# A change to a kernel

A Trainium2 kernel in raw Bass. Each change is traced through the code before it is run; then its result is given, and at the end why.

## The inputs

From the reference program:

~~~python
kernel_name = 'mk_adaln_attn_ffn_d1_seqx_r8_ec3b6a'
~~~

The reference program's inputs, by name, type and shape:

~~~text
x: float32 [8, 128, 256]
cond_2048: float32 [8, 256]
L0_cond_coupling: float32 [256, 256]
L0_cond_bias: float32 [256]
L0_attn_qkv: float32 [256, 768]
L0_attn_o_proj: float32 [256, 256]
L0_attn_gamma: float32 [256]
L0_attn_beta: float32 [256]
L0_cond2_Wq: float32 [16, 128, 8]
L0_cond2_Wk: float32 [16, 128, 8]
L0_cond2_Wv: float32 [16, 128, 8]
L0_cond2_Wo: float32 [128, 128]
L0_ffn_w_gate_up: float32 [2048, 256]
L0_ffn_w_down: float32 [256, 1024]
~~~

## The kernel

This version passes the check below.

~~~python
from contextlib import ExitStack
import concourse.bass as bass
from concourse import mybir
P = 128
B, T, N = 8, 128, 256
NC = N // P
COLS = NC * B
TOK = B * T
HALF = 512
INTER = 1024
NJ = INTER // P
HEADS, DK = 16, 8
DT = 0.01
EPS_P = 0.08
ALPHA, BETA, CLAMP = 0.7, 0.8, 20.0
P_SHIFT = ALPHA / BETA
E2 = 0.5 * DT * EPS_P
LN_EPS = 1e-5
NEG = -1e30
UNROLL = 8
MASKED = -3e38
STEP = [0.5 * DT, 0.5 * DT, DT, DT / 6.0]
LINEAR = [0.5 * DT, 0.5 * DT, DT, 1.0 / 3.0 + DT / 6.0]
CUBIC = [0.5 * DT / 3.0, 0.5 * DT / 3.0, DT / 3.0, DT / 18.0]
ALU = mybir.AluOpType
ACT = mybir.ActivationFunctionType
F32 = mybir.dt.float32
F16 = mybir.dt.float16
U32 = mybir.dt.uint32
AX_X = mybir.AxisListType.X
EXPONENT = 0x7F800000
def fhn_attention_ffn(nc, x_feat, x_tok, cond_feat, cond_row, coupling_t, bias, wq_t, wk_t, wv_t,
                      wo, gamma, beta, wq2_t, wk2_t, wv2_t, wo2, w_gate_up_t, w_down_t, out):
    with ExitStack() as ctx:
        def sb(name, shape, dt=F32):
            return ctx.enter_context(nc.sbuf_tensor(name, shape, dt))
        def sem(name):
            return ctx.enter_context(nc.semaphore(name))
        psum = ctx.enter_context(nc.psum_tensor("psum", [P, 8, HALF], F32))
        hid = sb("hid", [P, NJ, TOK])
        shared = hid[:, :, :].rearrange("p (a h) n -> p a (h n)", h=2)
        xf = shared[:, 0, :].rearrange("p (t c) -> p t c", c=COLS)
        qtok = shared[:, 1, :].rearrange("p (b n) -> p b n", b=B)
        xn = shared[:, 2, :].rearrange("p (b n) -> p b n", b=B)
        z = shared[:, 3, :].rearrange("p (c n) -> p c n", c=NC)
        xt = sb("xt", [P, B, N])
        cf = sb("cf", [P, COLS])
        ct = sb("ct", [P, NC, N])
        bias_sb = sb("bias_sb", [P, NC])
        wqt = sb("wqt", [P, NC, N])
        wkt = sb("wkt", [P, NC, N])
        wvt = sb("wvt", [P, NC, N])
        wo_sb = sb("wo_sb", [P, NC, N])
        gam = sb("gam", [P, NC])
        bet = sb("bet", [P, NC])
        hm = sb("hm", [P, B, N])
        wq2 = sb("wq2", [DK, P])
        wk2 = sb("wk2", [DK, P])
        wv2 = sb("wv2", [P, P])
        wo2_sb = sb("wo2_sb", [P, P])
        wgu = sb("wgu", [P, NC, 2 * INTER])
        wd = sb("wd", [P, NJ, N])
        ident = sb("ident", [P, P])
        causal = sb("causal", [P, T])
        cmax = sb("cmax", [P, 1])
        ones_row = sb("ones_row", [1, P])
        call = sb("call", [1, 1])
        cclip = sb("cclip", [1, 1])
        cpow = sb("cpow", [1, 2])
        cscale = sb("cscale", [P, 2])
        cscaled = sb("cscaled", [P, NC, N])
        c_hi = sb("c_hi", [P, NC, N], F16)
        c_lo = sb("c_lo", [P, NC, N], F16)
        gain = sb("gain", [P, 4])
        bias_d = sb("bias_d", [P, NC])
        drive = sb("drive", [P, T + 1, COLS])
        q = sb("q", [P, 4, COLS])
        qc = sb("qc", [P, COLS])
        p1 = sb("p1", [P, COLS])
        pu = sb("pu", [P, COLS])
        ps_ = sb("ps_", [P, COLS])
        p2 = sb("p2", [P, COLS])
        p3 = sb("p3", [P, COLS])
        p4 = sb("p4", [P, COLS])
        y = sb("y", [P, 4, COLS])
        g = sb("g", [P, 4, COLS])
        bq = sb("bq", [P, COLS])
        gp = sb("gp", [P, COLS])
        w = sb("w", [P, 4, COLS])
        drive_now = sb("drive_now", [P, COLS])
        r3 = sb("r3", [P, COLS])
        v1 = sb("v1", [P, COLS])
        v2 = sb("v2", [P, COLS])
        v3 = sb("v3", [P, COLS])
        s1 = sb("s1", [P, COLS])
        s2 = sb("s2", [P, COLS])
        u = sb("u", [P, 4, COLS])
        base = sb("base", [P, 4, COLS])
        th = psum[:, 2, 0:COLS]
        th_hi = sb("th_hi", [P, COLS], F16)
        th_lo = sb("th_lo", [P, COLS], F16)
        trace = sb("trace", [P, T, COLS])
        wqk = sb("wqk", [P, NC, N])
        wvo = sb("wvo", [P, NC, N])
        resid = sb("resid", [P, B, N])
        stats = sb("stats", [P, B, 6])
        mv = sb("mv", [P, B, 2])
        vare = sb("vare", [P, B])
        std = sb("std", [P, B])
        rstd = sb("rstd", [P, B])
        xnt = sb("xnt", [P, NC, TOK])
        vo = sb("vo", [P, B, N])
        sm = sb("sm", [P, B, T])
        nmax = sb("nmax", [P, B])
        ex = sb("ex", [P, B, T])
        rsum = sb("rsum", [P, B])
        rinv = sb("rinv", [P, B])
        ext = sb("ext", [P, B, T])
        x1 = sb("x1", [P, B, N])
        a2 = sb("a2", [P, P])
        wvo2 = sb("wvo2", [P, P])
        km = sb("km", [P, B, N])
        x1h = sb("x1h", [P, B, N])
        z2 = sb("z2", [P, B, N])
        vo2 = sb("vo2", [P, B, NC, P])
        sm2 = sb("sm2", [P, 2, NC, N])
        max2 = sb("max2", [P, B, NC])
        nmax2 = sb("nmax2", [P, B, NC])
        ex2 = sb("ex2", [P, 2, NC, N])
        sum2 = sb("sum2", [P, B, NC])
        inv2 = sb("inv2", [P, B, NC])
        r2 = sb("r2", [P, B, NC])
        ext2 = sb("ext2", [P, 2, NC, N])
        ht = xnt
        sg = sb("sg", [P, 2, HALF])
        yout = xt
        ct_in = sem("ct_in")
        cond_in = sem("cond_in")
        bias_in = sem("bias_in")
        xf_in = sem("xf_in")
        attn_in = sem("attn_in")
        xt_in = sem("xt_in")
        hm_in = sem("hm_in")
        w2_in = sem("w2_in")
        ffn_in = sem("ffn_in")
        zeroed = sem("zeroed")
        consts = sem("consts")
        cmax_done = sem("cmax_done")
        ones_done = sem("ones_done")
        cmax_row = sem("cmax_row")
        cpow_all = sem("cpow_all")
        cprep = sem("cprep")
        c_split = sem("c_split")
        bias_done = sem("bias_done")
        drive_done = sem("drive_done")
        gain_done = sem("gain_done")
        q_ready = [sem(f"q_ready{s}") for s in range(4)]
        clip_ready = sem("clip_ready")
        pu_ready = sem("pu_ready")
        hi_ready = [sem(f"hi_ready{s}") for s in range(4)]
        tanh_ready = [sem(f"tanh_ready{s}") for s in range(4)]
        lo_ready = [sem(f"lo_ready{s}") for s in range(4)]
        coupled = [sem(f"coupled{s}") for s in range(4)]
        w_ready = [sem(f"w_ready{s}") for s in range(4)]
        u_ready = [sem(f"u_ready{s}") for s in range(4)]
        base_ready = [sem(f"base_ready{s}") for s in range(4)]
        p_ready = [sem(f"p_ready{s}") for s in range(4)]
        gp_ready = sem("gp_ready")
        bq_ready = sem("bq_ready")
        drive_fed = sem("drive_fed")
        saved = sem("saved")
        folded = sem("folded")
        folded_out = sem("folded_out")
        km_done = sem("km_done")
        tq_ready = sem("tq_ready")
        tq_copied = sem("tq_copied")
        resid_done = sem("resid_done")
        stats_done = sem("stats_done")
        mv_done = sem("mv_done")
        var_done = sem("var_done")
        std_done = sem("std_done")
        rstd_done = sem("rstd_done")
        xn_done = sem("xn_done")
        xnt_psum = sem("xnt_psum")
        xnt_dve = sem("xnt_dve")
        xnt_act = sem("xnt_act")
        z_psum = sem("z_psum")
        z_dve = sem("z_dve")
        z_act = sem("z_act")
        vo_psum = sem("vo_psum")
        vo_dve = sem("vo_dve")
        vo_act = sem("vo_act")
        s_psum = sem("s_psum")
        sm_done = sem("sm_done")
        nmax_done = sem("nmax_done")
        ex_done = sem("ex_done")
        rinv_done = sem("rinv_done")
        ext_psum = sem("ext_psum")
        ext_dve = sem("ext_dve")
        ext_act = sem("ext_act")
        o_psum = sem("o_psum")
        x1_done = sem("x1_done")
        x1h_done = sem("x1h_done")
        z2_psum = sem("z2_psum")
        z2_dve = sem("z2_dve")
        z2_act = sem("z2_act")
        vo2_psum = sem("vo2_psum")
        vo2_dve = sem("vo2_dve")
        vo2_act = sem("vo2_act")
        s2_psum = sem("s2_psum")
        sm2_done = sem("sm2_done")
        nmax2_done = sem("nmax2_done")
        ex2_done = sem("ex2_done")
        inv2_done = sem("inv2_done")
        r2_done = sem("r2_done")
        ext2_psum = sem("ext2_psum")
        ext2_done = sem("ext2_done")
        h_psum = sem("h_psum")
        h_done = sem("h_done")
        gu_psum = sem("gu_psum")
        silu_done = sem("silu_done")
        hid_done = sem("hid_done")
        y_psum = sem("y_psum")
        y_done = sem("y_done")
        out_done = sem("out_done")
        block = ctx.enter_context(nc.Block())
        @block.sync
        def _(sp):
            sp.dma_start(ct[:, :, :], coupling_t).then_inc(ct_in, 16)
            sp.dma_start(cf[:, :], cond_feat).then_inc(cond_in, 16)
            sp.dma_start(bias_sb[:, :], bias).then_inc(bias_in, 16)
            sp.dma_start(xf[:, :, :], x_feat).then_inc(xf_in, 16)
            for dst, src in ((wqt, wq_t), (wkt, wk_t), (wvt, wv_t), (wo_sb, wo)):
                sp.dma_start(dst[:, :, :], src).then_inc(attn_in, 16)
            for dst, src in ((gam, gamma), (bet, beta)):
                sp.dma_start(dst[:, :], src).then_inc(attn_in, 16)
            sp.dma_start(wq2[:, :], wq2_t).then_inc(w2_in, 16)
            sp.dma_start(wk2[:, :], wk2_t).then_inc(w2_in, 16)
            sp.dma_start(wo2_sb[:, :], wo2).then_inc(w2_in, 16)
            for h in range(HEADS):
                sp.dma_start(wv2[h * DK:(h + 1) * DK, :], wv2_t).then_inc(w2_in, 16)
            sp.dma_start(hm[:, :, :].rearrange("p b n -> p (b n)"),
                         cond_row.partition_broadcast(P)).then_inc(hm_in, 16)
            sp.dma_start(xt[:, :, :], x_tok).then_inc(xt_in, 16)
            sp.dma_start(wgu[:, :, :], w_gate_up_t).then_inc(ffn_in, 16)
            sp.dma_start(wd[:, :, :], w_down_t).then_inc(ffn_in, 16)
            for b in range(B):
                sp.wait_ge(y_done, b + 1)
                sp.dma_start(out[b, :, :], yout[:, b, :]).then_inc(out_done, 16)
            sp.wait_ge(out_done, 16 * B)
        @block.gpsimd
        def _(pool):
            nc.gpsimd.memset(ident[:, :], 0.0).then_inc(zeroed, 1)
            nc.gpsimd.memset(causal[:, :], 0.0).then_inc(zeroed, 1)
            nc.gpsimd.memset(ones_row[:, :], 1.0).then_inc(ones_done, 1)
            pool.wait_ge(zeroed, 2)
            nc.gpsimd.affine_select(out=ident[:, :], in_=ident[:, :], compare_op=ALU.not_equal, fill=1.0,
                                    base=0, pattern=[[-1, P]], channel_multiplier=1).then_inc(consts, 1)
            nc.gpsimd.affine_select(out=causal[:, :], in_=causal[:, :], compare_op=ALU.is_ge, fill=MASKED,
                                    base=0, pattern=[[-1, T]], channel_multiplier=1).then_inc(consts, 1)
            pool.wait_ge(hm_in, 16)
            nc.gpsimd.tensor_scalar(km[:, :, :], hm[:, :, :], -1.0, 1.0, ALU.mult, ALU.add).then_inc(km_done, 1)
            pool.wait_ge(km_done, 1)
            nc.gpsimd.tensor_scalar(km[:, :, :], km[:, :, :], NEG, 1.0, ALU.mult, ALU.mult).then_inc(km_done, 1)
            pool.sem_inc(saved, 1)
            nc.gpsimd.memset(drive[:, T, :], 0.0).then_inc(drive_done, 1)
            pool.wait_ge(drive_done, 3)
            nc.gpsimd.tensor_copy(drive_now[:, :], drive[:, 0, :]).then_inc(drive_fed, 1)
            with pool.Fori(0, T) as t:
                pool.wait_ge(bq_ready, t + 1)
                nc.gpsimd.tensor_copy(drive_now[:, :], drive[:, bass.ds(t + 1, 1), :].rearrange("p a c -> p (a c)"))\
                    .then_inc(drive_fed, 1)
                pool.wait_ge(clip_ready, t + 2)
                nc.gpsimd.tensor_copy(trace[:, bass.ds(t, 1), :].rearrange("p a c -> p (a c)"),
                                      qc[:, :]).then_inc(saved, 1)
            pool.wait_ge(xt_in, 16)
            for i in range(4):
                pool.wait_ge(tq_copied, i + 1)
                nc.gpsimd.tensor_tensor(resid[:, 2 * i:2 * i + 2, :], xt[:, 2 * i:2 * i + 2, :],
                                        qtok[:, 2 * i:2 * i + 2, :], ALU.add).then_inc(resid_done, 1)
        @block.scalar
        def _(act):
            act.wait_ge(xf_in, 16)
            act.wait_ge(bias_done, 2)
            for c in range(NC):
                nc.scalar.activation(drive[:, 0:T, c * B:(c + 1) * B], xf[:, :, c * B:(c + 1) * B],
                                     ACT.Identity, bias=bias_d[:, c:c + 1],
                                     scale=0.5 * DT).then_inc(drive_done, 1)
            with act.Fori(0, T, UNROLL) as t0:
                count = [act.snap(t0 + k) for k in range(1, UNROLL + 1)]
                for now in count:
                    for s in range(4):
                        act.wait_ge(q_ready[s], now)
                        nc.scalar.activation(th_hi[:, :], q[:, s, :], ACT.Tanh).then_inc(hi_ready[s], 1)
                        nc.scalar.activation(th, q[:, s, :], ACT.Tanh).then_inc(tanh_ready[s], 1)
            for i in range(4):
                act.wait_ge(tq_ready, i + 1)
                nc.scalar.activation(qtok[:, 2 * i:2 * i + 2, :].rearrange("p a n -> p (a n)"),
                                     psum[:, i, :], ACT.Copy).then_inc(tq_copied, 1)
            act.wait_ge(var_done, 1)
            nc.scalar.activation(std[:, :], vare[:, :], ACT.Sqrt).then_inc(std_done, 1)
            act.wait_ge(attn_in, 16 * 6)
            for i in range(2):
                act.wait_ge(xnt_psum, i + 1)
                nc.scalar.activation(xnt[:, 1, i * HALF:(i + 1) * HALF], psum[:, 6 + i, :], ACT.Identity,
                                     bias=bet[:, 1:2], scale=gam[:, 1:2]).then_inc(xnt_act, 1)
            for i in range(2):
                act.wait_ge(z_psum, 2 * i + 2)
                nc.scalar.activation(z[:, 1, i * HALF:(i + 1) * HALF], psum[:, 2 + i, :],
                                     ACT.Copy).then_inc(z_act, 1)
            for i in range(2):
                act.wait_ge(vo_psum, 2 * i + 2)
                nc.scalar.activation(vo[:, 4 * i + 2:4 * i + 4, :].rearrange("p a n -> p (a n)"),
                                     psum[:, 5 + 2 * i, :], ACT.Copy).then_inc(vo_act, 1)
            for b in range(B):
                act.wait_ge(nmax_done, b // 4 + 1)
                nc.scalar.activation(ex[:, b, :], sm[:, b, :], ACT.Exp, bias=nmax[:, b:b + 1],
                                     accum_out=rsum[:, b:b + 1]).then_inc(ex_done, 1)
            act.wait_ge(ext_psum, 2)
            nc.scalar.activation(ext[:, 4:8, :].rearrange("p a n -> p (a n)"), psum[:, 3, :],
                                 ACT.Copy).then_inc(ext_act, 1)
            for i in range(4):
                act.wait_ge(z2_psum, i + 1)
                nc.scalar.activation(z2[:, 2 * i:2 * i + 2, :].rearrange("p a n -> p (a n)"),
                                     psum[:, i, :], ACT.Copy).then_inc(z2_act, 1)
            for i in range(4):
                act.wait_ge(vo2_psum, i + 1)
                nc.scalar.activation(vo2[:, 2 * i:2 * i + 2, :, :].rearrange("p a c n -> p (a c n)"),
                                     psum[:, 4 + i, :], ACT.Copy).then_inc(vo2_act, 1)
            for b in range(B):
                act.wait_ge(nmax2_done, b + 1)
                if b >= 2:
                    act.wait_ge(ext2_psum, b - 1)
                for c in range(NC):
                    nc.scalar.activation(ex2[:, b % 2, c, :], sm2[:, b % 2, c, :], ACT.Exp,
                                         bias=nmax2[:, b, c:c + 1],
                                         accum_out=sum2[:, b, c:c + 1]).then_inc(ex2_done, 1)
            for n in range(2 * NJ):
                act.wait_ge(gu_psum, n + 1)
                if n >= 2:
                    act.wait_ge(hid_done, n - 1)
                nc.scalar.activation(sg[:, n % 2, :], psum[:, 4 + 2 * (n % 2), :], ACT.Silu).then_inc(silu_done, 1)
        @block.vector
        def _(dve):
            stt = nc.vector.scalar_tensor_tensor
            dve.wait_ge(ct_in, 16)
            nc.vector.reduce_max(cmax[:, :], ct[:, :, :].rearrange("p c n -> p (c n)"), AX_X,
                                 apply_absolute_value=True).then_inc(cmax_done, 1)
            dve.wait_ge(bias_in, 16)
            nc.vector.tensor_scalar(bias_d[:, :], bias_sb[:, :], -P_SHIFT, 0.5 * DT, ALU.add,
                                    ALU.mult).then_inc(bias_done, 2)
            dve.wait_ge(cmax_row, 1)
            nc.vector.reduce_max(call[:, :], psum[0:1, 3, 0:P], AX_X).then_inc(cprep, 1)
            dve.wait_ge(cprep, 1)
            nc.vector.tensor_scalar(cclip[:, :], call[:, :], 2.0 ** -100, None, ALU.max).then_inc(cprep, 1)
            dve.wait_ge(cprep, 2)
            nc.vector.tensor_scalar(cpow[:, 0:1].bitcast(U32), cclip[:, :].bitcast(U32), EXPONENT, None,
                                    ALU.bitwise_and).then_inc(cprep, 1)
            nc.vector.tensor_scalar(cpow[:, 1:2].bitcast(U32), cclip[:, :].bitcast(U32), EXPONENT, EXPONENT,
                                    ALU.bitwise_and, ALU.bitwise_xor).then_inc(cprep, 1)
            dve.wait_ge(cpow_all, 1)
            nc.vector.tensor_copy(cscale[:, :], psum[:, 4, 0:2]).then_inc(cprep, 1)
            dve.wait_ge(cprep, 5)
            nc.vector.tensor_scalar(cscaled[:, :, :], ct[:, :, :], cscale[:, 1:2], 2.0 ** 12, ALU.mult,
                                    ALU.mult).then_inc(cprep, 1)
            for s in range(4):
                nc.vector.tensor_scalar(gain[:, s:s + 1], cscale[:, 0:1], STEP[s] * 2.0 ** -13, None,
                                        ALU.mult).then_inc(gain_done, 1)
            dve.wait_ge(cprep, 6)
            nc.vector.tensor_copy(c_hi[:, :, :], cscaled[:, :, :]).then_inc(cprep, 1)
            dve.wait_ge(cprep, 7)
            nc.vector.tensor_tensor(c_lo[:, :, :], cscaled[:, :, :], c_hi[:, :, :],
                                    ALU.subtract).then_inc(c_split, 1)
            dve.wait_ge(cond_in, 16)
            nc.vector.tensor_scalar(p1[:, :], cf[:, :], -P_SHIFT, None, ALU.add).then_inc(p_ready[0], 1)
            nc.vector.tensor_copy(qc[:, :], cf[:, :]).then_inc(clip_ready, 1)
            dve.sem_inc(pu_ready, 1)
            nc.vector.tensor_copy(q[:, 0, :], cf[:, :]).then_inc(q_ready[0], 1)
            dve.wait_ge(gain_done, 4)
            dve.wait_ge(drive_fed, 1)
            def axpy(dst, a, scalar, b, op1=ALU.add):
                return stt(out=dst, in0=a, scalar=scalar, in1=b, op0=ALU.mult, op1=op1)
            def square(s, qs):
                return stt(out=w[:, s, :], in0=qs, scalar=CUBIC[s], in1=qs, op0=ALU.mult,
                           op1=ALU.mult).then_inc(w_ready[s], 1)
            def cubic(s, qs, now):
                dve.wait_ge(w_ready[s], now)
                stt(out=u[:, s, :], in0=w[:, s, :], scalar=LINEAR[s], in1=qs, op0=ALU.subtract,
                    op1=ALU.mult).then_inc(u_ready[s], 1)
            def split_tanh(s, now):
                dve.wait_ge(tanh_ready[s], now)
                nc.vector.tensor_tensor(th_lo[:, :], th, th_hi[:, :], ALU.subtract).then_inc(lo_ready[s], 1)
            def sum_base(s, now):
                dve.wait_ge(u_ready[s], now)
                axpy(base[:, s, :], g[:, s, :], 1.0 / 3.0 if s == 3 else 1.0, u[:, s, :],
                     ALU.subtract).then_inc(base_ready[s], 1)
            def add_coupling(s, now):
                dve.wait_ge(coupled[s], now)
                stt(out=q[:, (s + 1) % 4, :].rearrange("p (c b) -> p c b", c=NC), in0=psum[:, 0:NC, 0:B],
                    scalar=gain[:, s:s + 1], in1=base[:, s, :].rearrange("p (c b) -> p c b", c=NC),
                    op0=ALU.mult, op1=ALU.add).then_inc(q_ready[(s + 1) % 4], 1)
            def stage_one_inputs(now):
                dve.wait_ge(p_ready[0], now)
                axpy(gp[:, :], p1[:, :], -0.5 * DT, drive_now[:, :]).then_inc(gp_ready, 1)
                dve.wait_ge(clip_ready, now)
                square(0, qc[:, :])
                dve.wait_ge(gp_ready, now)
                nc.vector.tensor_tensor(g[:, 0, :], gp[:, :], qc[:, :], ALU.add)
            with dve.Fori(0, T, UNROLL) as t0:
                count = [dve.snap(t0 + k) for k in range(1, UNROLL + 2)]
                for now, after in zip(count, count[1:]):
                    stage_one_inputs(now)
                    split_tanh(0, now)
                    cubic(0, qc[:, :], now)
                    axpy(y[:, 0, :], p1[:, :], -BETA, qc[:, :])
                    sum_base(0, now)
                    dve.wait_ge(base_ready[0], now)
                    nc.vector.tensor_tensor(bq[:, :], qc[:, :], drive_now[:, :], ALU.add).then_inc(bq_ready, 1)
                    add_coupling(0, now)
                    axpy(p2[:, :], y[:, 0, :], E2, p1[:, :])
                    dve.wait_ge(q_ready[1], now)
                    square(1, q[:, 1, :])
                    axpy(g[:, 1, :], y[:, 0, :], -0.5 * DT * E2, g[:, 0, :])
                    axpy(v1[:, :], qc[:, :], -2.0, bq[:, :])
                    cubic(1, q[:, 1, :], now)
                    split_tanh(1, now)
                    axpy(y[:, 1, :], p2[:, :], -BETA, q[:, 1, :])
                    sum_base(1, now)
                    axpy(r3[:, :], bq[:, :], 2.0, qc[:, :], ALU.subtract)
                    dve.wait_ge(base_ready[1], now)
                    nc.vector.tensor_tensor(v2[:, :], v1[:, :], q[:, 1, :], ALU.add)
                    add_coupling(1, now)
                    axpy(p3[:, :], y[:, 1, :], E2, p1[:, :]).then_inc(p_ready[2], 1)
                    dve.wait_ge(q_ready[2], now)
                    square(2, q[:, 2, :])
                    axpy(s1[:, :], y[:, 1, :], 2.0, y[:, 0, :])
                    dve.wait_ge(p_ready[2], now)
                    axpy(g[:, 2, :], p3[:, :], -DT, r3[:, :])
                    cubic(2, q[:, 2, :], now)
                    split_tanh(2, now)
                    dve.wait_ge(drive_fed, after)
                    axpy(y[:, 2, :], p3[:, :], -BETA, q[:, 2, :])
                    sum_base(2, now)
                    dve.wait_ge(base_ready[2], now)
                    axpy(v3[:, :], q[:, 2, :], 2.0, v2[:, :])
                    add_coupling(2, now)
                    axpy(s2[:, :], y[:, 2, :], 2.0, s1[:, :])
                    axpy(p4[:, :], y[:, 2, :], 2.0 * E2, p1[:, :]).then_inc(p_ready[3], 1)
                    dve.wait_ge(q_ready[3], now)
                    square(3, q[:, 3, :])
                    dve.wait_ge(p_ready[3], now)
                    axpy(g[:, 3, :], p4[:, :], -0.5 * DT, v3[:, :])
                    cubic(3, q[:, 3, :], now)
                    split_tanh(3, now)
                    axpy(ps_[:, :], s2[:, :], DT * EPS_P / 6.0, p1[:, :])
                    dve.wait_ge(saved, now)
                    axpy(y[:, 3, :], p4[:, :], -BETA, q[:, 3, :])
                    sum_base(3, now)
                    dve.wait_ge(base_ready[3], now)
                    axpy(pu[:, :], y[:, 3, :], DT * EPS_P / 6.0, ps_[:, :]).then_inc(pu_ready, 1)
                    add_coupling(3, now)
                    dve.wait_ge(pu_ready, after)
                    nc.vector.tensor_scalar(p1[:, :], pu[:, :], -CLAMP - P_SHIFT, CLAMP - P_SHIFT, ALU.max,
                                            ALU.min).then_inc(p_ready[0], 1)
                    dve.wait_ge(q_ready[0], after)
                    nc.vector.tensor_scalar(qc[:, :], q[:, 0, :], -CLAMP, CLAMP, ALU.max,
                                            ALU.min).then_inc(clip_ready, 1)
            dve.wait_ge(folded, 1)
            nc.vector.tensor_copy(wqk[:, :, :].rearrange("p c n -> p (c n)"), psum[:, 4, :]).then_inc(folded_out, 1)
            nc.vector.tensor_copy(wvo[:, :, :].rearrange("p c n -> p (c n)"), psum[:, 5, :]).then_inc(folded_out, 1)
            nc.vector.tensor_scalar(a2[:, :], psum[:, 6, 0:P], DK ** -0.5, None, ALU.mult)
            nc.vector.tensor_copy(wvo2[:, :], psum[:, 6, P:2 * P]).then_inc(folded_out, 1)
            for b in range(B):
                dve.wait_ge(tq_copied, b // 2 + 1)
                nc.vector.bn_stats(stats[:, b, :], qtok[:, b, :]).then_inc(stats_done, 1)
            for b in range(B):
                dve.wait_ge(stats_done, b + 1)
                nc.vector.bn_aggr(mv[:, b, :], stats[:, b, :]).then_inc(mv_done, 1)
            dve.wait_ge(mv_done, B)
            nc.vector.tensor_scalar(vare[:, :], mv[:, :, 1], LN_EPS, None, ALU.add).then_inc(var_done, 1)
            dve.wait_ge(std_done, 1)
            nc.vector.reciprocal(rstd[:, :], std[:, :]).then_inc(rstd_done, 1)
            dve.wait_ge(rstd_done, 1)
            for b in range(B):
                nc.vector.tensor_scalar(xn[:, b, :], qtok[:, b, :], mv[:, b, 0:1], rstd[:, b:b + 1],
                                        ALU.subtract, ALU.mult).then_inc(xn_done, 1)
            dve.wait_ge(attn_in, 16 * 6)
            for i in range(2):
                dve.wait_ge(xnt_psum, i + 1)
                nc.vector.tensor_scalar(xnt[:, 0, i * HALF:(i + 1) * HALF], psum[:, 4 + i, :], gam[:, 0:1],
                                        bet[:, 0:1], ALU.mult, ALU.add).then_inc(xnt_dve, 1)
            for i in range(2):
                dve.wait_ge(z_psum, 2 * i + 1)
                nc.vector.tensor_copy(z[:, 0, i * HALF:(i + 1) * HALF], psum[:, i, :]).then_inc(z_dve, 1)
            for i in range(2):
                dve.wait_ge(vo_psum, 2 * i + 1)
                nc.vector.tensor_copy(vo[:, 4 * i:4 * i + 2, :].rearrange("p a n -> p (a n)"),
                                      psum[:, 4 + 2 * i, :]).then_inc(vo_dve, 1)
            dve.wait_ge(consts, 2)
            for i in range(2):
                dve.wait_ge(s_psum, i + 1)
                stt(out=sm[:, 4 * i:4 * i + 4, :], in0=psum[:, i, :].rearrange("p (a n) -> p a n", a=4),
                    scalar=float(N) ** -0.5, in1=causal[:, None, :].to_broadcast([P, 4, T]), op0=ALU.mult,
                    op1=ALU.add).then_inc(sm_done, 1)
                dve.wait_ge(sm_done, i + 1)
                nc.vector.tensor_reduce(nmax[:, 4 * i:4 * i + 4], sm[:, 4 * i:4 * i + 4, :], AX_X, ALU.max,
                                        negate=True).then_inc(nmax_done, 1)
            dve.wait_ge(ex_done, B)
            nc.vector.reciprocal(rinv[:, :], rsum[:, :]).then_inc(rinv_done, 1)
            dve.wait_ge(ext_psum, 1)
            nc.vector.tensor_copy(ext[:, 0:4, :].rearrange("p a n -> p (a n)"), psum[:, 2, :]).then_inc(ext_dve, 1)
            dve.wait_ge(rinv_done, 1)
            dve.wait_ge(resid_done, 4)
            for b in range(B):
                dve.wait_ge(o_psum, b // 2 + 1)
                stt(out=x1[:, b, :], in0=psum[:, 4 + b // 2, (b % 2) * N:(b % 2 + 1) * N], scalar=rinv[:, b:b + 1],
                    in1=resid[:, b, :], op0=ALU.mult, op1=ALU.add).then_inc(x1_done, 1)
            dve.wait_ge(hm_in, 16)
            for b in range(B):
                dve.wait_ge(x1_done, b + 1)
                nc.vector.tensor_tensor(x1h[:, b, :], x1[:, b, :], hm[:, b, :], ALU.mult).then_inc(x1h_done, 1)
            dve.wait_ge(km_done, 2)
            def masked_max(b):
                dve.wait_ge(s2_psum, b + 1)
                if b >= 2:
                    dve.wait_ge(ex2_done, 2 * (b - 1))
                for c in range(NC):
                    nc.vector.tensor_tensor_reduce(out=sm2[:, b % 2, c, :], in0=psum[:, b % 2, c * N:(c + 1) * N],
                                                   in1=km[:, b, :], scale=1.0, scalar=MASKED, op0=ALU.add,
                                                   op1=ALU.max, accum_out=max2[:, b, c:c + 1]).then_inc(sm2_done, 1)
                dve.wait_ge(sm2_done, 2 * (b + 1))
                nc.vector.tensor_scalar(nmax2[:, b, :], max2[:, b, :], -1.0, None, ALU.mult).then_inc(nmax2_done, 1)
            def turned(b):
                dve.wait_ge(ext2_psum, b + 1)
                nc.vector.tensor_copy(ext2[:, b % 2, :, :].rearrange("p c n -> p (c n)"),
                                      psum[:, 2, :]).then_inc(ext2_done, 1)
                nc.vector.reciprocal(inv2[:, b, :], sum2[:, b, :]).then_inc(inv2_done, 1)
                dve.wait_ge(inv2_done, b + 1)
                nc.vector.tensor_tensor(r2[:, b, :], inv2[:, b, :],
                                        cf[:, :].rearrange("p (c b) -> p b c", c=NC)[:, b, :],
                                        ALU.mult).then_inc(r2_done, 1)
            def weighed(b):
                dve.wait_ge(h_psum, b + 1)
                dve.wait_ge(r2_done, b + 1)
                nc.vector.tensor_tensor(ht[:, :, b * P:(b + 1) * P],
                                        psum[:, 3, 0:2 * P].rearrange("p (c e) -> p c e", c=NC),
                                        r2[:, b, :, None].to_broadcast([P, NC, P]), ALU.mult).then_inc(h_done, 1)
            def gated(n):
                dve.wait_ge(silu_done, n + 1)
                j, half = n % NJ, n // NJ
                nc.vector.tensor_tensor(hid[:, j, half * HALF:(half + 1) * HALF], sg[:, n % 2, :],
                                        psum[:, 5 + 2 * (n % 2), :], ALU.mult).then_inc(hid_done, 1)
            def finish(b):
                dve.wait_ge(y_psum, b // 2 + 1)
                nc.vector.tensor_tensor(yout[:, b, :], psum[:, b // 2, (b % 2) * N:(b % 2 + 1) * N],
                                        x1[:, b, :], ALU.add).then_inc(y_done, 1)
            masked_max(0)
            masked_max(1)
            for b in range(B):
                turned(b)
                if b + 2 < B:
                    masked_max(b + 2)
                weighed(b)
            for half in range(2):
                for j in range(NJ):
                    gated(half * NJ + j)
                for b in range(4 * half, 4 * half + 4):
                    finish(b)
        @block.tensor
        def _(pe):
            mm = nc.tensor.matmul
            pe.wait_ge(consts, 1)
            pe.wait_ge(cmax_done, 1)
            nc.tensor.transpose(psum[0:1, 3, 0:P], cmax[:, :], ident[:, :]).then_inc(cmax_row, 1)
            pe.wait_ge(ones_done, 1)
            pe.wait_ge(cprep, 4)
            mm(psum[:, 4, 0:2], ones_row[:, :], cpow[:, :], start=True, stop=True).then_inc(cpow_all, 1)
            pe.wait_ge(c_split, 1)
            def couple(m, part, th_part, start, stop):
                for k in range(NC):
                    last = mm(psum[:, m, 0:B], part[:, k, m * P:(m + 1) * P], th_part[:, k * B:(k + 1) * B],
                              start=(start and k == 0), stop=(stop and k == NC - 1))
                return last
            with pe.Fori(0, T, UNROLL) as t0:
                count = [pe.snap(t0 + k) for k in range(1, UNROLL + 1)]
                for now in count:
                    for s in range(4):
                        pe.wait_ge(hi_ready[s], now)
                        for m in range(NC):
                            couple(m, c_hi, th_hi, True, False)
                            couple(m, c_lo, th_hi, False, False)
                        pe.wait_ge(lo_ready[s], now)
                        for m in range(NC):
                            last = couple(m, c_hi, th_lo, False, True)
                        last.then_inc(coupled[s], 1)
            pe.wait_ge(consts, 1)
            pe.wait_ge(saved, T + 1)
            pe.wait_ge(q_ready[0], T + 1)
            for b in range(B):
                for c in range(NC):
                    last = nc.tensor.transpose(psum[:, b // 2, (b % 2) * N + c * P:(b % 2) * N + (c + 1) * P],
                                               trace[:, :, c * B + b], ident[:, :])
                if b % 2:
                    last.then_inc(tq_ready, 1)
            pe.wait_ge(attn_in, 16 * 6)
            for i, (left, right) in enumerate(((wqt, wkt), (wvt, wo_sb))):
                for m in range(NC):
                    for k in range(NC):
                        last = mm(psum[:, 4 + i, m * N:(m + 1) * N], left[:, k, m * P:(m + 1) * P], right[:, k, :],
                                  start=(k == 0), stop=(k == NC - 1))
            pe.wait_ge(w2_in, 16 * (3 + HEADS))
            mm(psum[:, 6, 0:P], wq2[:, :], wk2[:, :], start=True, stop=True)
            mm(psum[:, 6, P:2 * P], wv2[:, :], wo2_sb[:, :], start=True, stop=True).then_inc(folded, 1)
            pe.wait_ge(folded_out, 3)
            for b in range(B):
                pe.wait_ge(xn_done, b + 1)
                for c in range(NC):
                    last = nc.tensor.transpose(psum[:, 4 + 2 * c + b // 4, (b % 4) * P:(b % 4 + 1) * P],
                                               xn[:, b, c * P:(c + 1) * P], ident[:, :])
                if b % 4 == 3:
                    last.then_inc(xnt_psum, 1)
            pe.wait_ge(tq_copied, 4)
            for i in range(2):
                pe.wait_ge(xnt_dve, i + 1)
                pe.wait_ge(xnt_act, i + 1)
                for m in range(NC):
                    for k in range(NC):
                        last = mm(psum[:, 2 * m + i, :], wqk[:, k, m * P:(m + 1) * P],
                                  xnt[:, k, i * HALF:(i + 1) * HALF], start=(k == 0), stop=(k == NC - 1))
                    last.then_inc(z_psum, 1)
            for b in range(B):
                for k in range(NC):
                    last = mm(psum[:, 4 + b // 2, (b % 2) * N:(b % 2 + 1) * N], xnt[:, k, b * P:(b + 1) * P],
                              wvo[:, k, :], start=(k == 0), stop=(k == NC - 1))
                if b % 2:
                    last.then_inc(vo_psum, 1)
            pe.wait_ge(z_dve, 2)
            pe.wait_ge(z_act, 2)
            for b in range(B):
                for k in range(NC):
                    last = mm(psum[:, b // 4, (b % 4) * T:(b % 4 + 1) * T], z[:, k, b * P:(b + 1) * P],
                              xnt[:, k, b * P:(b + 1) * P], start=(k == 0), stop=(k == NC - 1))
                if b % 4 == 3:
                    last.then_inc(s_psum, 1)
            for b in range(B):
                pe.wait_ge(ex_done, b + 1)
                last = nc.tensor.transpose(psum[:, 2 + b // 4, (b % 4) * T:(b % 4 + 1) * T], ex[:, b, :], ident[:, :])
                if b % 4 == 3:
                    last.then_inc(ext_psum, 1)
            pe.wait_ge(vo_dve, 2)
            pe.wait_ge(vo_act, 2)
            for b in range(B):
                if b % 4 == 0:
                    pe.wait_ge((ext_dve, ext_act)[b // 4], 1)
                last = mm(psum[:, 4 + b // 2, (b % 2) * N:(b % 2 + 1) * N], ext[:, b, :], vo[:, b, :],
                          start=True, stop=True)
                if b % 2:
                    last.then_inc(o_psum, 1)
            pe.wait_ge(sm_done, 2)
            for i in range(4):
                pe.wait_ge(x1_done, 2 * i + 2)
                mm(psum[:, i, :], a2[:, :], x1[:, 2 * i:2 * i + 2, :].rearrange("p a n -> p (a n)"),
                   start=True, stop=True).then_inc(z2_psum, 1)
            pe.wait_ge(x1_done, B)
            for b in range(B):
                for c in range(NC):
                    last = mm(psum[:, 4 + b // 2, (b % 2) * N + c * P:(b % 2) * N + (c + 1) * P],
                              x1[:, b, c * P:(c + 1) * P], wvo2[:, :], start=True, stop=True)
                if b % 2:
                    last.then_inc(vo2_psum, 1)
            def scores2(b):
                if b == 0:
                    pe.wait_ge(z2_act, 4)
                else:
                    pe.wait_ge(sm2_done, max(2 * (b - 1), 0))
                pe.wait_ge(x1h_done, b + 1)
                for c in range(NC):
                    last = mm(psum[:, b % 2, c * N:(c + 1) * N], z2[:, b, c * P:(c + 1) * P], x1h[:, b, :],
                              start=True, stop=True)
                last.then_inc(s2_psum, 1)
            def turn2(b):
                pe.wait_ge(ex2_done, 2 * b + 2)
                if b >= 1:
                    pe.wait_ge(ext2_done, b)
                for c in range(NC):
                    for k in range(NC):
                        last = nc.tensor.transpose(psum[:, 2, k * N + c * P:k * N + (c + 1) * P],
                                                   ex2[:, b % 2, c, k * P:(k + 1) * P], ident[:, :])
                last.then_inc(ext2_psum, 1)
            def weigh2(b):
                pe.wait_ge(ext2_done, b + 1)
                if b == 0:
                    pe.wait_ge(vo2_act, 4)
                else:
                    pe.wait_ge(h_done, b)
                for c in range(NC):
                    for k in range(NC):
                        last = mm(psum[:, 3, c * P:(c + 1) * P], ext2[:, b % 2, k, c * P:(c + 1) * P],
                                  vo2[:, b, k, :], start=(k == 0), stop=(k == NC - 1))
                last.then_inc(h_psum, 1)
            scores2(0)
            scores2(1)
            for b in range(B):
                turn2(b)
                if b + 2 < B:
                    scores2(b + 2)
                weigh2(b)
            pe.wait_ge(ffn_in, 32)
            pe.wait_ge(h_done, B)
            for half in range(2):
                for j in range(NJ):
                    n = half * NJ + j
                    if n >= 2:
                        pe.wait_ge(hid_done, n - 1)
                    for gu in range(2):
                        for k in range(NC):
                            last = mm(psum[:, 4 + 2 * (n % 2) + gu, :],
                                      wgu[:, k, gu * INTER + j * P:gu * INTER + (j + 1) * P],
                                      ht[:, k, half * HALF:(half + 1) * HALF],
                                      start=(k == 0), stop=(k == NC - 1))
                    last.then_inc(gu_psum, 1)
                pe.wait_ge(hid_done, NJ * (half + 1))
                for b in range(4 * half, 4 * half + 4):
                    for j in range(NJ):
                        last = mm(psum[:, b // 2, (b % 2) * N:(b % 2 + 1) * N], hid[:, j, b * P:(b + 1) * P],
                                  wd[:, j, :], start=(j == 0), stop=(j == NJ - 1))
                    if b % 2:
                        last.then_inc(y_psum, 1)
def kernel(x, cond_2048, L0_cond_coupling, L0_cond_bias, L0_attn_qkv, L0_attn_o_proj, L0_attn_gamma,
           L0_attn_beta, L0_cond2_Wq, L0_cond2_Wk, L0_cond2_Wv, L0_cond2_Wo, L0_ffn_w_gate_up, L0_ffn_w_down):
    import numpy as np
    import concourse.bacc as bacc
    from concourse.bass_utils import run_bass_kernel_spmd
    def chunks(a):
        a = np.asarray(a)
        a = a.reshape(a.shape[0] // P, P, *a.shape[1:])
        return np.ascontiguousarray(np.moveaxis(a, 0, 1))
    x = np.asarray(x)
    cond = np.asarray(cond_2048)
    qkv = np.asarray(L0_attn_qkv)
    arrays = {
        "x_feat": np.ascontiguousarray(x.reshape(B, T, NC, P).transpose(3, 1, 2, 0).reshape(P, T, COLS)),
        "x_tok": np.ascontiguousarray(x.transpose(1, 0, 2)),
        "cond_feat": np.ascontiguousarray(cond.reshape(B, NC, P).transpose(2, 1, 0).reshape(P, COLS)),
        "cond_row": np.ascontiguousarray(cond.reshape(B * N)),
        "coupling_t": chunks(np.asarray(L0_cond_coupling).T),
        "bias": chunks(L0_cond_bias),
        "wq_t": chunks(qkv[:, 0:N].T),
        "wk_t": chunks(qkv[:, N:2 * N].T),
        "wv_t": chunks(qkv[:, 2 * N:3 * N].T),
        "wo": chunks(L0_attn_o_proj),
        "gamma": chunks(L0_attn_gamma),
        "beta": chunks(L0_attn_beta),
        "wq2_t": np.ascontiguousarray(np.asarray(L0_cond2_Wq)[1].T),
        "wk2_t": np.ascontiguousarray(np.asarray(L0_cond2_Wk)[1].T),
        "wv2_t": np.ascontiguousarray(np.asarray(L0_cond2_Wv)[1].T),
        "wo2": np.ascontiguousarray(np.asarray(L0_cond2_Wo)),
        "w_gate_up_t": chunks(np.asarray(L0_ffn_w_gate_up).T),
        "w_down_t": chunks(np.asarray(L0_ffn_w_down).T),
    }
    nc = bacc.Bacc("TRN2", target_bir_lowering=False, num_devices=1)
    args = [nc.dram_tensor(f"in_{k}", a.shape, mybir.dt.from_np(a.dtype), kind="ExternalInput").ap()
            for k, a in arrays.items()]
    out = nc.dram_tensor("out_y", (B, T, N), F32, kind="ExternalOutput").ap()
    fhn_attention_ffn(nc, *args, out)
    result = run_bass_kernel_spmd(nc, [{f"in_{k}": a for k, a in arrays.items()}], core_ids=[0])
    return result.results[0]["out_y"]
~~~

## The check

Each version is built for the chip and then run in the instruction-level simulator with its race detector on. The run must end, and the outputs must be finite and agree with the reference within bounds. A version can fail by a data race, a semaphore race, a deadlock, NaN or inf, wrong values, a read of memory that it has not written, or a refusal by the build. The simulator fills memory that was never written with NaN and refuses most reads of bytes that still belong to an earlier tile.

## Change 1, to the kernel above

~~~diff
--- before.py
+++ after.py
@@ -97,6 +97,7 @@
         u = sb("u", [P, 4, COLS])
         base = sb("base", [P, 4, COLS])
         th = psum[:, 2, 0:COLS]
+        q_act = psum[:, 3, 0:COLS]
         th_hi = sb("th_hi", [P, COLS], F16)
         th_lo = sb("th_lo", [P, COLS], F16)
         trace = sb("trace", [P, T, COLS])
@@ -155,6 +156,7 @@
         drive_done = sem("drive_done")
         gain_done = sem("gain_done")
         q_ready = [sem(f"q_ready{s}") for s in range(4)]
+        act_ready = [sem(f"act_ready{s}") for s in range(4)]
         clip_ready = sem("clip_ready")
         pu_ready = sem("pu_ready")
         hi_ready = [sem(f"hi_ready{s}") for s in range(4)]
@@ -290,9 +292,9 @@
                 count = [act.snap(t0 + k) for k in range(1, UNROLL + 1)]
                 for now in count:
                     for s in range(4):
-                        act.wait_ge(q_ready[s], now)
-                        nc.scalar.activation(th_hi[:, :], q[:, s, :], ACT.Tanh).then_inc(hi_ready[s], 1)
-                        nc.scalar.activation(th, q[:, s, :], ACT.Tanh).then_inc(tanh_ready[s], 1)
+                        act.wait_ge(act_ready[s], now)
+                        nc.scalar.activation(th_hi[:, :], q_act, ACT.Tanh).then_inc(hi_ready[s], 1)
+                        nc.scalar.activation(th, q_act, ACT.Tanh).then_inc(tanh_ready[s], 1)
             for i in range(4):
                 act.wait_ge(tq_ready, i + 1)
                 nc.scalar.activation(qtok[:, 2 * i:2 * i + 2, :].rearrange("p a n -> p (a n)"),
@@ -375,7 +377,8 @@
             nc.vector.tensor_scalar(p1[:, :], cf[:, :], -P_SHIFT, None, ALU.add).then_inc(p_ready[0], 1)
             nc.vector.tensor_copy(qc[:, :], cf[:, :]).then_inc(clip_ready, 1)
             dve.sem_inc(pu_ready, 1)
-            nc.vector.tensor_copy(q[:, 0, :], cf[:, :]).then_inc(q_ready[0], 1)
+            nc.vector.tensor_copy(q_act, cf[:, :]).then_inc(act_ready[0], 1)
+            dve.sem_inc(q_ready[0], 1)
             dve.wait_ge(gain_done, 4)
             dve.wait_ge(drive_fed, 1)
             def axpy(dst, a, scalar, b, op1=ALU.add):
@@ -396,9 +399,10 @@
                      ALU.subtract).then_inc(base_ready[s], 1)
             def add_coupling(s, now):
                 dve.wait_ge(coupled[s], now)
-                stt(out=q[:, (s + 1) % 4, :].rearrange("p (c b) -> p c b", c=NC), in0=psum[:, 0:NC, 0:B],
-                    scalar=gain[:, s:s + 1], in1=base[:, s, :].rearrange("p (c b) -> p c b", c=NC),
-                    op0=ALU.mult, op1=ALU.add).then_inc(q_ready[(s + 1) % 4], 1)
+                for dst, ready in ((q_act, act_ready[(s + 1) % 4]), (q[:, (s + 1) % 4, :], q_ready[(s + 1) % 4])):
+                    stt(out=dst.rearrange("p (c b) -> p c b", c=NC), in0=psum[:, 0:NC, 0:B],
+                        scalar=gain[:, s:s + 1], in1=base[:, s, :].rearrange("p (c b) -> p c b", c=NC),
+                        op0=ALU.mult, op1=ALU.add).then_inc(ready, 1)
             def stage_one_inputs(now):
                 dve.wait_ge(p_ready[0], now)
                 axpy(gp[:, :], p1[:, :], -0.5 * DT, drive_now[:, :]).then_inc(gp_ready, 1)
~~~

### Trace

1. The hunks in order.
 - Hunk 1 adds `q_act = psum[:, 3, 0:COLS]`: PSUM bank 3, 16 fp32 columns, 128 partitions.
 - Hunk 2 adds four semaphores `act_ready0..3`.
 - Hunk 3: ScalarE waits on `act_ready[s]` instead of `q_ready[s]`, and both Tanh activations read `q_act` instead of `q[:, s, :]`.
 - Hunk 4: the initial copy goes to `q_act` with `act_ready[0]`; `q[:, 0, :]` is no longer written there; `dve.sem_inc(q_ready[0], 1)` stands in for its increment.
 - Hunk 5: `add_coupling` issues two `stt`, first to `q_act` with `act_ready`, then to `q[:, (s+1)%4, :]` with `q_ready`.

2. Operand legality. `q_act` is fp32 in PSUM; VectorE may write 4-byte dtypes there and ScalarE may read. The first `stt` reads `psum[:, 0:NC, 0:B]`, one PSUM tensor input; `in1=base` and the scalar are SBUF. The one-PSUM-input limit holds, and output to PSUM is allowed. `q_act.rearrange("p (c b) -> p c b", c=NC)` splits 16 into 2 by 8, matching. The `th` operand is also an AP from `psum`, so `q_act` without further indexing is usable. Activation PSUM to PSUM, bank 3 to bank 2, has the matching 16-column shape. Legal.

3. Other users of bank 3. Before the loop, PE writes `psum[0:1, 3, 0:P]` by the transpose and VectorE reads it into `call`, incrementing `cprep` to 1, then waits `cprep` 1. The new `tensor_copy(q_act, ...)` follows later in VectorE's program, after waits for `cprep` 7, `cmax_row` and so on. The PE write is complete by `cmax_row`, and the read by `cprep` 1. Bank 4 is separate. Closed by `dve.wait_ge(cprep, 1)`.

4. After the loop PE transposes token pairs into bank `b // 2`, so b=6,7 write bank 3. PE waits `saved >= T+1` and `q_ready[0] >= T+1`, T+1 = 129. Last accesses to bank 3: ScalarE's reads at s=3 of the last step, and VectorE's final write of `q_act` in `add_coupling(3, 128)`. The final `q_ready[0]` increment belongs to the second `stt`, issued after the first on the same engine. Does its completion cover the first? VectorE is strict FIFO; completion of the second implies the first finished, and the DRAIN passage says the next op ordinarily does not start until the pipe empties. However, the skill also warns that a same-engine read-after-write without a wait can be stale; that concerns starting, not ends. The second `stt` completing implies the first's write landed in order. Moreover, `saved` reaching 129 needs `clip_ready` 129, from the clip after `q_ready[0]`. The ScalarE reads precede `tanh_ready[3]` and `lo_ready`, then `coupled[3]`, which precedes that `stt`. Ordered.

5. Does the q_ready[0] `sem_inc` race? Counts: the first is 1 by `sem_inc`, then one per trip, giving `after` = 2 at the first trip's end and 129 at the end. The sequencer's `sem_inc` may fire before earlier engine work finishes. Who waits on `q_ready[0]` at value 1? ScalarE formerly did; now no one. VectorE's `dve.wait_ge(q_ready[0], after)` needs 2 or more; PE needs 129. So value 1 guards nothing. Could the sequencer increment be unordered with the engine's increment for a wait of 2? Value 2 requires both, and the `sem_inc` is issued earlier on the same queue, many waits ahead of the `stt`; the passing code has `dve.sem_inc(pu_ready, 1)` of the same form, followed by a VectorE increment to 2 and a wait. Both increments come from VectorE. Closed by the `sem_inc` coming first in VectorE's program.

6. Is `q[:, 0, :]` read before it is written? Step one reads: `square(0, qc)`, `cubic(0, qc)`, `g` from `qc`. `q[:, 0, :]` is read only in the clip after `add_coupling(3)`, which writes it. No unwritten read, closed by `stage_one_inputs` using `qc[:, :]`.

7. Trip 1, stage 0. ScalarE waits `act_ready[0] >= 1`, the copy's increment, reads `q_act` twice, writes `th_hi` and bank 2. VectorE waits `tanh_ready[0]` in `split_tanh`, PE waits `lo_ready[0]`, VectorE waits `coupled[0] >= 1` and overwrites `q_act` with the stage 1 input. WAR: is the first Tanh read also finished? `hi_ready[0]` was waited by PE before its matmuls, whose last sets `coupled`. The second read is covered by `tanh_ready[0]`. A single buffer therefore suffices. `act_ready[1]` reaches 1 per step; ScalarE waits `now` = 1.

8. Now collisions with the doubled `stt`: the second reads banks 0 and 1 after the first has raised `act_ready[1]`. Sequence: the first `stt` completes; ScalarE starts Tanh into `th_hi`, raising `hi_ready[1]`; PE then waits `hi_ready[1] >= 1` and starts `couple(m, c_hi, th_hi, True, False)`, writing `psum[:, 0, 0:B]` and bank 1. What orders that write after the second `stt`'s read of `psum[:, 0:NC, 0:B]`? In the old code `q_ready[1]` came from the sole reader, so ScalarE's wait covered it. Now the chain to PE is `act_ready[1]` from the first `stt` → `hi_ready[1]` → matmul. The second `stt` signals only `q_ready[1]`, which VectorE itself waits on before `square(1, ...)`. PE waits on `hi_ready` and nothing else before the first matmuls.

9. Is there another route to PE? `lo_ready[1]` comes from `split_tanh(1)`, after VectorE's `dve.wait_ge(q_ready[1], now)`; but PE waits on it only after the `c_hi`/`c_lo` times `th_hi` matmuls, which include the `start=True` overwrite. ScalarE waits only `act_ready`. So the read of banks 0 and 1 by the second `stt` and PE's overwrite are unordered: a write after read on the same bytes, and the same bank with two engines. By timing, the ScalarE activation takes about 200 ns and the `stt` similar, so the values may come out right, but no semaphore orders them.

10. The same gap occurs for s=1,2,3 and each time step; at s=3, `act_ready[0]` releases the next time step's stage 0 while the second `stt` for `q[:, 0, :]` reads banks 0 and 1. In the final time step no further stage follows, so the PE wait `q_ready[0] >= 129` covers that one.

11. Other parts briefly. `base[:, s, :]` is read by both `stt`; it is rewritten by VectorE only, a whole time step later. Bank 3 write by VectorE against the ScalarE read is ordered by `act_ready`. The `th` bank 2 write at stage 1 against VectorE's read in `split_tanh(0)`: `coupled[0]` follows `lo_ready[0]`, so ordered. No deadlock: `act_ready` counts reach 128 for the needed waits.

12. Weighing: the one fault is step 8, the second `stt` reading banks 0 and 1 with nothing ordering it before PE's `start=True` matmul of the next stage. It is present from the first trip on every schedule as a missing order, so a race detector should report it. No earlier NaN, hang or refusal was found. The forecast is a data race on the coupling PSUM.

Verdict before the run: it fails with a data race (chance of passing: 10 in 100).

### Result

The version failed with a data race.

~~~text
PsumBankConflict: PSUM bank conflict (core 0): PE WRITE(psum) and the earlier DVE READ(psum) both use PSUM bank 0, partitions 0-31, and nothing orders them: the earlier instruction is DVE instruction #27 and engine PE is only synchronized with DVE instructions through #26.
Prior Instruction I-473 : DVE TensorScalarPtr out=[dt.float32@q_set+16:[[64, 128], [1, 16]]] in=[dt.float32@psum_set:[[4096, 128], [512, 2], [1, 8]], dt.float32@gain_set:[[4, 128], [1, 1]], dt.float32@base_set:[[64, 128], [1, 16]]] op0=AluOpType.mult reverse0=False op1=AluOpType.add reverse1=False apply_transpose=False is_tensor_scalar_addr=False is_scalar_tensor_tensor=True is_tensor_tensor_scan=False negate_second_output=False  update:S[q_ready1]++1
Current Instruction I-1407 :  PE Matmult wait:S[hi_ready1]>=R[PE_tmp_1390] out=[dt.float32@psum_set:[[4096, 128], [1, 8]]] in=[dt.float16@th_hi_set:[[16, 128], [1, 8]], dt.float16@c_hi_set:[[512, 128], [1, 128]]] start_tensor_calc=True stop_tensor_calc=False tile_size=(128, 128) tile_position=(0, 0) 
~~~

## Trying a fix

Steps 8 and 9 found it: DVE #27 is the second `stt`, reading `psum[:, 0:NC, 0:B]` and raising `q_ready1`; PE I-1407, released by `hi_ready1`, knows DVE only through #26. A PE wait on `q_ready[s]` supplies the order at every stage.

~~~diff
--- before.py
+++ after.py
@@ -590,4 +590,5 @@
                 for now in count:
                     for s in range(4):
+                        pe.wait_ge(q_ready[s], now)
                         pe.wait_ge(hi_ready[s], now)
                         for m in range(NC):
~~~

The `q_ready[s]` count `now` comes from the second `stt`, so PE overwrites banks 0 and 1 only after both reads; at trip 1, stage 0, the `sem_inc` supplies it. Each later increment follows PE's own `coupled`, so neither a deadlock nor a semaphore race should arise. ScalarE still starts from `act_ready`. The remaining risk is a second fault around bank 3 or the sequencer increment; both orders trace through. Chance of passing: 90 in 100.

The patched version passed the check.

The run confirms the cure in the simulator; the patched version was not run on a chip. The wait gives up the overlap of the next stage's first matmuls with the second `stt`; ScalarE's early start on `q_act` stays. Listing the `q` pair first in `add_coupling` is another place, not tried, that would delay ScalarE's release.

## Why change 1 failed

The deciding rule is on the Trainium skill's PSUM page: a TensorE write and a VectorE read of one bank and quadrant at once is a `PSUM_COLLISION`, and the read mostly returns wrong data. So every reader needs an order before the next writer. Before the change one `stt` was the only reader, and `act.wait_ge(q_ready[s], now)` carried its completion to PE. On a chip nothing orders the pair in the failing version; whether they overlap was not run.

The trace in hindsight. The forecast before the change was run was right, and step 8 decided it; step 9 closed the other route through `lo_ready`. Step 5 counts one increment of `q_ready[0]` per trip and puts value 2 at the first trip's end. A trip of `Fori(0, T, UNROLL)` holds eight time steps, so value 2 comes at the end of the first time step and the count is 9 at the first trip's end; "trip 1, stage 0" in the text on the fix likewise means the first time step. The failing run settles the pair at stage 1. The patched version keeps the `sem_inc` and also has PE wait for its value 1, and the checker accepts it.

To carry over. When a PSUM result is read more than once, check that the next writer's wait chain covers every read of that bank and quadrant by another engine, not only the read whose semaphore releases the writer.
